# A change to a kernel

A Trainium2 kernel in Tile for eight cores. Each change is traced through the code before it is run; then its result is given, and at the end why.

## The reference

~~~python
import numpy as np
import jax
import jax.numpy as jnp
def _softmax(x, axis=-1):
    return jax.nn.softmax(x, axis=axis)
def _gelu(x):
    return jax.nn.gelu(x, approximate=True)
def _silu(x):
    return jax.nn.silu(x)
def _sigmoid(x):
    return jax.nn.sigmoid(x)
def _layernorm(x, axis=-1, eps=1e-05):
    m = jnp.mean(x, axis=axis, keepdims=True)
    v = jnp.var(x, axis=axis, keepdims=True)
    return (x - m) / jnp.sqrt(v + eps)
def _scatter_add(tgt, idx, src, axis=0):
    return tgt.at[idx].add(src)
def _segment_sum(src, seg, n):
    return jax.ops.segment_sum(src, seg, n)
kernel_name = 'mk_macaron_d1_jaxref_r8_813a41'
def setup_float32(seed: int=0):
    np.random.seed(seed)
    _w = jnp.asarray
    def _L0_attn_setup():
        import jax, jax.numpy as jnp
        import numpy as np
        HIDDEN = 128
        HEADS = 16
        HEAD_DIM = HIDDEN // HEADS
        B, S = (4, 256)
        key = jax.random.key(0)
        ks = jax.random.split(key, 10)
        scale = 1.0 / np.sqrt(HIDDEN)
        def lin(k):
            return jax.random.uniform(k, (HIDDEN, HIDDEN), jnp.float32, -scale, scale)
        return {'x': jax.random.normal(ks[0], (B, S, HIDDEN), jnp.float32), 'Wq': lin(ks[1]), 'bq': jnp.zeros((HIDDEN,), jnp.float32), 'Wk': lin(ks[2]), 'bk': jnp.zeros((HIDDEN,), jnp.float32), 'Wv': lin(ks[3]), 'bv': jnp.zeros((HIDDEN,), jnp.float32), 'Wo': lin(ks[4]), 'bo': jnp.zeros((HIDDEN,), jnp.float32), 'head_mask': jnp.ones((HEADS,), jnp.float32)}
    _L0_attn_in = _L0_attn_setup()
    def _L0_ffn_setup():
        import jax, jax.numpy as jnp
        import numpy as np
        B, S, D = (1, 256, 128)
        E, K, F = (8, 2, 176)
        NS = 2
        SCALE = 2.5
        def _swiglu_mlp(x, wg, wu, wd):
            return jax.nn.silu(x @ wg) * (x @ wu) @ wd
        key = jax.random.key(0)
        ks = jax.random.split(key, 8)
        s = 0.02
        return {'hidden_states': jax.random.normal(ks[0], (B, S, D), jnp.float32), 'gate_w': jax.random.normal(ks[1], (E, D), jnp.float32) * s, 'w_gate': jax.random.normal(ks[2], (E, D, F), jnp.float32) * s, 'w_up': jax.random.normal(ks[3], (E, D, F), jnp.float32) * s, 'w_down': jax.random.normal(ks[4], (E, F, D), jnp.float32) * s, 'sw_gate': jax.random.normal(ks[5], (D, F * NS), jnp.float32) * s, 'sw_up': jax.random.normal(ks[6], (D, F * NS), jnp.float32) * s, 'sw_down': jax.random.normal(ks[7], (F * NS, D), jnp.float32) * s}
    _L0_ffn_in = _L0_ffn_setup()
    _d = {'L0_attn_x': _L0_attn_in['x'], 'L0_attn_Wq': _L0_attn_in['Wq'], 'L0_attn_bq': _L0_attn_in['bq'], 'L0_attn_Wk': _L0_attn_in['Wk'], 'L0_attn_bk': _L0_attn_in['bk'], 'L0_attn_Wv': _L0_attn_in['Wv'], 'L0_attn_bv': _L0_attn_in['bv'], 'L0_attn_Wo': _L0_attn_in['Wo'], 'L0_attn_bo': _L0_attn_in['bo'], 'L0_attn_head_mask': _L0_attn_in['head_mask'], 'L0_ffn_gate_w': _L0_ffn_in['gate_w'], 'L0_ffn_w_gate': _L0_ffn_in['w_gate'], 'L0_ffn_w_up': _L0_ffn_in['w_up'], 'L0_ffn_w_down': _L0_ffn_in['w_down'], 'L0_ffn_sw_gate': _L0_ffn_in['sw_gate'], 'L0_ffn_sw_up': _L0_ffn_in['sw_up'], 'L0_ffn_sw_down': _L0_ffn_in['sw_down']}
    _x0 = _d['L0_attn_x']
    _d['L0_attn_x'] = jax.random.normal(jax.random.fold_in(jax.random.key(0), 1), (16, 512, 128), dtype=_x0.dtype)
    del _x0
    return _d
def reference_float32(L0_attn_x, L0_attn_Wq, L0_attn_bq, L0_attn_Wk, L0_attn_bk, L0_attn_Wv, L0_attn_bv, L0_attn_Wo, L0_attn_bo, L0_attn_head_mask, L0_ffn_gate_w, L0_ffn_w_gate, L0_ffn_w_up, L0_ffn_w_down, L0_ffn_sw_gate, L0_ffn_sw_up, L0_ffn_sw_down):
    def _L0_attn_ref(x, Wq, bq, Wk, bk, Wv, bv, Wo, bo, head_mask):
        import jax, jax.numpy as jnp
        import numpy as np
        HIDDEN = 128
        HEADS = 16
        HEAD_DIM = HIDDEN // HEADS
        B, S = (4, 256)
        b, s, _ = x.shape
        q = (x @ Wq.T + bq).reshape(b, s, HEADS, HEAD_DIM)
        k = (x @ Wk.T + bk).reshape(b, s, HEADS, HEAD_DIM)
        v = (x @ Wv.T + bv).reshape(b, s, HEADS, HEAD_DIM)
        attn = jnp.einsum('bqhd,bkhd->bhqk', q, k) / np.sqrt(HEAD_DIM).astype(np.float32)
        attn = jax.nn.softmax(attn, axis=-1)
        attn = attn * head_mask[None, :, None, None]
        out = jnp.einsum('bhqk,bkhd->bqhd', attn, v).reshape(b, s, HIDDEN)
        return out @ Wo.T + bo
    def _L0_ffn_ref(hidden_states, gate_w, w_gate, w_up, w_down, sw_gate, sw_up, sw_down):
        import jax, jax.numpy as jnp
        import numpy as np
        B, S, D = (1, 256, 128)
        E, K, F = (8, 2, 176)
        NS = 2
        SCALE = 2.5
        def _swiglu_mlp(x, wg, wu, wd):
            return jax.nn.silu(x @ wg) * (x @ wu) @ wd
        identity = hidden_states
        x = hidden_states.reshape(-1, hidden_states.shape[-1])
        T = x.shape[0]
        logits = x.astype(jnp.float32) @ gate_w.astype(jnp.float32).T
        scores = jax.nn.softmax(logits, axis=-1)
        topk_w, topk_i = jax.lax.top_k(scores, K)
        topk_w = topk_w / (topk_w.sum(-1, keepdims=True) + 1e-20) * SCALE
        combine = jnp.zeros((T, E), jnp.float32).at[jnp.arange(T)[:, None], topk_i].set(topk_w)
        g = jax.nn.silu(jnp.einsum('td,edf->etf', x, w_gate)) * jnp.einsum('td,edf->etf', x, w_up)
        expert_out = jnp.einsum('etf,efd->etd', g, w_down)
        y = jnp.einsum('te,etd->td', combine, expert_out).astype(x.dtype)
        y = y.reshape(identity.shape)
        return y + _swiglu_mlp(identity, sw_gate, sw_up, sw_down)
    x = L0_attn_x
    x = x + 0.5 * _L0_ffn_ref(_layernorm(x, axis=-1), L0_ffn_gate_w, L0_ffn_w_gate, L0_ffn_w_up, L0_ffn_w_down, L0_ffn_sw_gate, L0_ffn_sw_up, L0_ffn_sw_down)
    x = x + _L0_attn_ref(_layernorm(x, axis=-1), L0_attn_Wq, L0_attn_bq, L0_attn_Wk, L0_attn_bk, L0_attn_Wv, L0_attn_bv, L0_attn_Wo, L0_attn_bo, L0_attn_head_mask)
    x = x + 0.5 * _L0_ffn_ref(_layernorm(x, axis=-1), L0_ffn_gate_w, L0_ffn_w_gate, L0_ffn_w_up, L0_ffn_w_down, L0_ffn_sw_gate, L0_ffn_sw_up, L0_ffn_sw_down)
    return x
_drawn_inputs = setup_float32
def setup_float32(seed=0):
    import zlib
    import numpy as np
    out = dict(_drawn_inputs(seed))
    spreads = {'L0_attn_bq': (0.0, 0.8),
     'L0_attn_bk': (0.0, 0.8),
     'L0_attn_bv': (0.0, 0.1),
     'L0_attn_bo': (0.0, 0.1)}
    factors = {'L0_attn_Wq': 5.166,
     'L0_attn_Wk': 5.061,
     'L0_attn_Wv': 3.099,
     'L0_ffn_gate_w': 5.436,
     'L0_ffn_w_gate': 4.739,
     'L0_ffn_w_up': 4.699,
     'L0_ffn_w_down': 4.7,
     'L0_ffn_sw_gate': 5.903,
     'L0_ffn_sw_up': 5.89,
     'L0_ffn_sw_down': 5.904}
    for name, (base, spread) in spreads.items():
        noise = np.random.default_rng([zlib.crc32(name.encode()), seed]).standard_normal(out[name].shape)
        drawn = base * np.exp(spread * noise) if base else spread * noise
        out[name] = jnp.asarray(drawn.astype(out[name].dtype))
    for name, factor in factors.items():
        out[name] = (out[name] * factor).astype(out[name].dtype)
    return out
def setup_inputs():
    return {k: jnp.asarray(v).astype(jnp.bfloat16) for k, v in setup_float32(0).items()}
def reference(**inputs):
    out = reference_float32(**{k: v.astype(jnp.float32) for k, v in inputs.items()})
    return jax.tree.map(lambda v: v.astype(jnp.bfloat16), out)
~~~

## The kernel

This version passes the check below.

~~~python
import concourse.bass as bass
import concourse.tile as tile
from concourse import mybir
from concourse.masks import make_identity
BF = mybir.dt.bfloat16
HF = mybir.dt.float16
F32 = mybir.dt.float32
ACT = mybir.ActivationFunctionType
OP = mybir.AluOpType
AX = mybir.AxisListType
ET = mybir.EngineType
NB = 2
T = 512
NT = 4
D = 128
E = 8
F = 176
NR = 11
NS = 3
SF = 352
NC = NR + NS
Q = 256
SCALE = 8 ** -0.5
KAPPA = 7.1
RC_MIN, RC_MAX = 1e-34, 1e28
CHUNKS = [NR, NR + 1, NR + 2] + list(range(NR))
def input_shard_spec():
    return {"L0_attn_x": (("core_a", "core_b", "hbm"), None, None)}
class K:
    pass
def run(gen):
    for _ in gen:
        pass
class Fill:
    def __init__(self, rate):
        self.rate, self.credit, self.now, self.chains, self.late = rate, 0.0, 0, [], []
    def flush(self):
        late, self.late = self.late, []
        for f in late:
            f()
    def add(self, gen, front=False, want=None):
        c = K()
        c.gen, c.last = gen, self.now if want is None else self.now - 9
        c.want = next(gen, None) if want is None else want
        if c.want is not None:
            self.chains.insert(0, c) if front else self.chains.append(c)
    def step(self):
        self.now += 1
        self.heavy = 0
        self.credit = min(self.credit + self.rate, max(2.0, self.rate))
        bank = False
        for c in list(self.chains):
            while c.want is not None:
                flags, wait = c.want
                if self.now - c.last < wait or ("a" in flags and bank) or ("h" in flags and self.credit < 1.0):
                    break
                bank = bank or "a" in flags
                if "h" in flags:
                    self.credit -= 1.0
                    self.heavy += 1
                c.last = self.now
                c.want = next(c.gen, None)
            if c.want is None:
                self.chains.remove(c)
    def drain(self):
        while self.chains:
            self.flush()
            self.step()
        self.flush()
def load_weights(s):
    nc, tc, ins, cp = s.nc, s.tc, s.ins, s.const
    s.xin = [cp.tile([128, NT, D], BF, name=f"xin{b}") for b in range(NB)]
    def load_x(b):
        nc.sync.dma_start(out=s.xin[b][:], in_=ins["L0_attn_x"][b].rearrange("(p t) d -> p t d", t=NT))
    def load(eng, name, shape, src, dt=BF):
        t = cp.tile(shape, dt, name=name)
        eng.dma_start(out=t[:], in_=src)
        return t
    load_x(0)
    s.gw = load(nc.scalar, "gw", [E, D], ins["L0_ffn_gate_w"][:, :])
    s.swg = cp.tile([128, NS * 128], BF, name="swg")
    s.swu = cp.tile([128, NS * 128], BF, name="swu")
    s.swd = cp.tile([128, NS, D], BF, name="swd")
    nc.scalar.dma_start(out=s.swg[:, 0:SF], in_=ins["L0_ffn_sw_gate"][:, :])
    nc.sync.dma_start(out=s.swu[:, 0:SF], in_=ins["L0_ffn_sw_up"][:, :])
    s.wg = load(nc.scalar, "wg", [128, E, F], ins["L0_ffn_w_gate"].rearrange("e d f -> d e f"))
    s.wu = load(nc.sync, "wu", [128, E, F], ins["L0_ffn_w_up"].rearrange("e d f -> d e f"))
    s.raw = {n: load(nc.sync, "raw" + n, [128, 128], ins["L0_attn_" + n][:, :]) for n in ("Wk", "Wq", "Wv", "Wo")}
    s.wd = load(nc.sync, "wd", [128, NR, D], ins["L0_ffn_w_down"].rearrange("e (r j) d -> (e r) j d", j=NR))
    nc.sync.dma_start(out=s.swd[:, 0:2, :], in_=ins["L0_ffn_sw_down"][0:256, :].rearrange("(c p) d -> p c d", p=128))
    nc.sync.dma_start(out=s.swd[0:96, 2, :], in_=ins["L0_ffn_sw_down"][256:352, :])
    s.bpad = {}
    for n in ("bk", "bq"):
        s.bpad[n] = cp.tile([128, 4], BF, name=n + "_pad")
        nc.vector.memset(s.bpad[n][:], 1.0 if n == "bk" else 0.0)
        nc.sync.dma_start(out=s.bpad[n][0:128:4, :], in_=ins["L0_attn_" + n].rearrange("(g i) -> i g", g=4))
    load_x(1)
    def col(name, n):
        return load(nc.sync, name + "_c", [n, 1], ins["L0_attn_" + name].rearrange("(p o) -> p o", o=1))
    s.bq_b, s.bk_b, s.bv_b = col("bq", 128), col("bk", 128), col("bv", 128)
    s.hm_b = col("head_mask", 16)
    s.bo_b = load(nc.sync, "bo_r", [1, 128], ins["L0_attn_bo"].rearrange("(o d) -> o d", o=1))
    s.identh = cp.tile([128, 128], HF, name="identh")
    make_identity(nc, s.identh[:])
    s.ident = cp.tile([128, 128], BF, name="ident")
    nc.vector.tensor_copy(s.ident[:], s.identh[:])
    s.mhalf = cp.tile([128, NT], F32, name="mhalf")
    nc.vector.memset(s.mhalf[:], -0.5)
    s.tb = cp.tile([128, E], F32, name="tb")
    for e in range(E):
        nc.vector.memset(s.tb[:, e:e + 1], -1e-5 * e)
    s.onesq = cp.tile([128, 128], BF, name="onesq")
    nc.vector.memset(s.onesq[:], 1.0)
    s.zero = cp.tile([128, T], BF, name="zero")
    nc.vector.memset(s.zero[:], 0.0)
    nc.vector.memset(s.swg[:, SF:], 0.0)
    nc.vector.memset(s.swu[:, SF:], 0.0)
    nc.vector.memset(s.swd[96:128, 2, :], 0.0)
    s.kp = [cp.tile([128, 4, T], HF, name=f"kp{b}") for b in range(NB)]
    s.qp = [cp.tile([128, 4, T], HF, name=f"qp{b}") for b in range(NB)]
    s.vp = [cp.tile([128, NT, 16, 32], HF, name=f"vp{b}") for b in range(NB)]
    nc.vector.memset(s.vp[0][:], 0.0)
    nc.vector.memset(s.vp[0][:, :, :, 8:9], 1.0)
    nc.gpsimd.memset(s.kp[1][:], 1.0)
    warm(s, 9)
    ps = s.acc([128, 512], BF, "wT_ps")
    nc.tensor.transpose(ps[:, 0:E], s.gw[:], s.ident[0:E, 0:E])
    s.gwT = cp.tile([128, E], BF, name="gwT")
    nc.vector.tensor_copy(s.gwT[:], ps[:, 0:E])
def warm(s, n):
    sp = s.sp.tile([128, 2, T], F32, name="sp")
    for i in range(n):
        s.nc.tensor.matmul(sp[:, i % 2, :], s.onesq[:], s.zero[:], start=True, stop=True)
def clear_pads(s):
    nc, cp = s.nc, s.const
    s.wpad = {}
    for n in ("Wk", "Wq"):
        s.wpad[n] = cp.tile([128, 4, 32, 4], BF, name="pad" + n)
        nc.gpsimd.memset(s.wpad[n][:], 0.0)
    s.selh = cp.tile([16, 128], BF, name="selh")
    nc.gpsimd.memset(s.selh[:], 1.0)
    nc.gpsimd.affine_select(out=s.selh[:], in_=s.selh[:], pattern=[[1, 128]], compare_op=OP.is_ge,
                            fill=0.0, base=0, channel_multiplier=-8)
    nc.gpsimd.affine_select(out=s.selh[:], in_=s.selh[:], pattern=[[-1, 128]], compare_op=OP.is_ge,
                            fill=0.0, base=7, channel_multiplier=8)
    s.wsq = cp.tile([128, 2, 128], BF, name="wsq")
    for i, n in enumerate(("Wk", "Wq")):
        nc.gpsimd.tensor_tensor(s.wsq[:, i, :], s.raw[n][:], s.raw[n][:], OP.mult)
def attn_weights(s):
    nc, cp, raw = s.nc, s.const, s.raw
    ps = s.acc([128, 4, 128], BF, "wT_ps")
    for i, n in enumerate(("Wk", "Wq", "Wv", "Wo")):
        nc.tensor.transpose(ps[:, i, :], raw[n][:], s.ident[:])
    wall = cp.tile([128, 4, 128], BF, name="wall")
    nc.scalar.copy(wall[:], ps[:])
    s.wT = {n: wall[:, i, :] for i, n in enumerate(("Wk", "Wq", "Wv", "Wo"))}
    for n in ("Wk", "Wq"):
        nc.gpsimd.tensor_copy(s.wpad[n][:, :, :, 0], s.wT[n].rearrange("p (g i) -> p g i", g=4))
    yield
    pw = s.acc([128, 512], F32, "ws_ps")
    nc.tensor.matmul(pw[:, 0:256], s.onesq[:], s.wsq[:].rearrange("p a b -> p (a b)"), start=True, stop=True)
    w2 = cp.tile([128, 2], F32, name="w2")
    nc.vector.tensor_reduce(w2[:], pw[:, 0:256].rearrange("p (a b) -> p a b", a=2), AX.X, OP.add)
    pr = cp.tile([128, 1], F32, name="w2p")
    nc.vector.tensor_scalar(pr[:], w2[:, 0:1], w2[:, 1:2], None, OP.mult)
    sh = cp.tile([128, 1], F32, name="shf")
    nc.gpsimd.tensor_tensor(sh[:], pr[:], s.mhalf[:, 0:1], OP.pow)
    yield
    yield
    pm = s.acc([128, 512], F32, "wm_ps")
    nc.tensor.matmul(pm[:, 0:1], s.selh[:], s.hm_b[:], start=True, stop=True)
    hm = cp.tile([128, 1], F32, name="hm")
    nc.vector.tensor_copy(hm[:], pm[:, 0:1])
    s.woT = cp.tile([128, 128], BF, name="woT")
    nc.vector.tensor_scalar(s.woT[:], s.wT["Wo"], hm[:], None, OP.mult)
    yield
    shift = cp.tile([128, 1], F32, name="shift")
    nc.vector.tensor_scalar(shift[:], sh[:], pr[:], -KAPPA / 128 / SCALE, OP.mult, OP.mult)
    row = cp.tile([128, 1], F32, name="shrow")
    nc.vector.tensor_reduce(row[:], s.ident[:, 1:128:32], AX.X, OP.add)
    s.col = cp.tile([128, 1], F32, name="shcol")
    nc.vector.tensor_scalar(s.col[:], row[:], shift[:], None, OP.mult)
    s.bias = {}
    for n, t, c in (("bkp", s.bpad["bk"], 4), ("bqp", s.bpad["bq"], 4), ("bk", s.bk_b, 1), ("bq", s.bq_b, 1)):
        s.bias[n] = cp.tile([128, c], F32, name=n + "_f")
        if n == "bqp":
            nc.vector.tensor_scalar(s.bias[n][:], t[:], s.col[:], None, OP.add)
        else:
            nc.vector.tensor_copy(s.bias[n][:], t[:])
    bvr = cp.tile([128, 128], BF, name="bvr")
    nc.vector.tensor_copy(bvr[:], s.bv_b[:].to_broadcast([128, 128]))
    yield
    pb = s.acc([128, 512], F32, "wb_ps")
    nc.tensor.matmul(pb[:, 0:128], bvr[:], s.woT[:], start=True, stop=False)
    nc.tensor.matmul(pb[:, 0:128], s.onesq[0:1, :], s.bo_b[:], start=False, stop=True)
    s.bfin = cp.tile([128, 128], F32, name="bfin")
    nc.vector.tensor_copy(s.bfin[:], pb[:, 0:128])
    yield
def norm_pair(s, x, t0, xn):
    nc = s.nc
    st = s.work.tile([128, 2, 6], F32, name="ln_st")
    mv = s.work.tile([128, 2, 2], F32, name="ln_mv")
    rs = s.work.tile([128, 2], F32, name="ln_rs")
    for t in range(2):
        nc.vector.bn_stats(st[:, t, :], x[:, t0 + t, :])
    for t in range(2):
        nc.vector.bn_aggr(mv[:, t, :], st[:, t, :])
    nc.vector.tensor_scalar(rs[:], mv[:, :, 1], 1e-5, None, OP.add)
    p = nc.gpsimd.tensor_tensor(rs[:], rs[:], s.mhalf[:, 0:2], OP.pow)
    def apply():
        for t in range(2):
            nc.vector.tensor_scalar(xn[:, t0 + t, :], x[:, t0 + t, :], mv[:, t, 0:1], rs[:, t:t + 1],
                                    OP.subtract, OP.mult)
    return p, apply
def layernorm(s, x, nt):
    xn = s.work.tile([128, NT, D], HF, name="ln_xn")
    parts = [norm_pair(s, x, t0, xn) for t0 in range(0, nt, 2)]
    for _, apply in parts:
        apply()
    return xn, parts[-1][0]
def flip(s, xn, nt, out):
    nc = s.nc
    ps = s.acc([128, NT, 128], HF, "tr_ps")
    for t in range(nt):
        nc.tensor.transpose(ps[:, t, :], xn[:, t, :], s.identh[:])
    nc.vector.tensor_copy(out, ps[:, 0:nt, :].rearrange("p a b -> p (a b)"))
def logits(s, xT, nt):
    nc = s.nc
    sh = [128, nt, E]
    def tl(name, shape, dt=F32):
        return s.work.tile([128, NT] + shape, dt, name=name)[:, 0:nt]
    pl = s.acc([128, NT, E], F32, "rt_ps")[:, 0:nt]
    for t in range(nt):
        nc.tensor.matmul(pl[:, t, :], xT[:, 128 * t:128 * t + 128], s.gwT[:], start=True, stop=True)
    lg = tl("rt_lg", [E])
    nc.vector.tensor_tensor(lg, pl, s.tb[:].unsqueeze(1).to_broadcast(sh), OP.add)
    top = tl("rt_top", [8])
    for t in range(nt):
        nc.vector.max(top[:, t, :], lg[:, t, :])
    dl = tl("rt_dl", [E])
    nc.vector.tensor_tensor(dl, lg, top[:, :, 0:1].to_broadcast(sh), OP.subtract)
    mk = tl("rt_mk", [E])
    nc.vector.tensor_tensor(mk, lg, top[:, :, 1:2].to_broadcast(sh), OP.is_ge)
    return dl, mk
def combine(s, dl, mk, nt):
    nc = s.nc
    sh = [128, nt, E]
    def tl(name, shape, dt=F32):
        return s.work.tile([128, NT] + shape, dt, name=name)[:, 0:nt]
    ex = tl("rt_ex", [E])
    nc.scalar.activation(ex, dl, ACT.Exp)
    em = tl("rt_em", [E])
    nc.vector.tensor_tensor(em, ex, mk, OP.mult)
    s12 = tl("rt_s12", [])
    nc.vector.tensor_reduce(s12, em, AX.X, OP.add)
    z = tl("rt_z", [])
    nc.vector.tensor_reduce(z, ex, AX.X, OP.add)
    dn = tl("rt_dn", [])
    nc.vector.scalar_tensor_tensor(dn, z, 1e-20, s12, OP.mult, OP.add)
    rc = tl("rt_rc", [])
    nc.vector.reciprocal(rc, dn)
    cw = tl("rt_cw", [E])
    nc.vector.scalar_tensor_tensor(cw, em, 2.5, rc.unsqueeze(2).to_broadcast(sh), OP.mult, OP.mult)
    cr = tl("rt_cr", [E, 16], HF)
    nc.gpsimd.tensor_copy(cr, cw.unsqueeze(3).to_broadcast([128, nt, E, 16]))
    return cr
def spread(s, cr, nt, tl, eng):
    nc = s.nc
    pc = tl
    for t in range(nt):
        nc.tensor.matmul(pc[:, 128 * t:128 * t + 128], cr[:, t].rearrange("p e r -> p (e r)"), s.identh[:],
                         start=True, stop=True)
    cb = s.work.tile([128, T], HF, name="rt_cb")
    eng(cb[:, 0:128 * nt], pc[:, 0:128 * nt])
    return cb
def gate_up(s, c, xT, pg, pu):
    nc = s.nc
    wgv = s.wg[:].rearrange("d e (r j) -> d j (e r)", j=NR)
    wuv = s.wu[:].rearrange("d e (r j) -> d j (e r)", j=NR)
    lg = wgv[:, c] if c < NR else s.swg[:, 128 * (c - NR):128 * (c - NR) + 128]
    lu = wuv[:, c] if c < NR else s.swu[:, 128 * (c - NR):128 * (c - NR) + 128]
    nc.tensor.matmul(pg, lg, xT, start=True, stop=True)
    nc.tensor.matmul(pu, lu, xT, start=True, stop=True)
def down(s, h, t, py):
    nc = s.nc
    for k, c in enumerate(CHUNKS):
        lw = s.wd[:, c, :] if c < NR else s.swd[:, c - NR, :]
        nc.tensor.matmul(py, h[:, c, 128 * t:128 * t + 128], lw, start=k == 0, stop=k == NC - 1)
def ffn_fill(s, x, out):
    nc, w = s.nc, s.work
    n = 256
    yield "l", 0
    xn, _ = layernorm(s, x, 2)
    yield "a", 4
    xT = w.tile([128, n], HF, name="ffn_xT")
    flip(s, xn, 2, xT[:])
    yield "a", 2
    dl, mk = logits(s, xT, 2)
    yield "l", 3
    cr = combine(s, dl, mk, 2)
    h = s.hid.tile([128, NC, n], HF, name="ffn_h")
    cb = None
    held = []
    for k, c in enumerate(CHUNKS):
        if k == 5:
            yield "l", 1
            cb = spread(s, cr, 2, s.gu.tile([128, T], F32, name="gu"), nc.vector.tensor_copy)
        yield "h", 0
        gu = s.gu.tile([128, 2, n], F32, name="gu")
        gate_up(s, c, xT[:], gu[:, 0], gu[:, 1])
        def rest(c=c, gu=gu, cb=cb):
            th = w.tile([128, n], HF, name="ffn_th", bufs=3)
            nc.scalar.activation(th[:], gu[:, 0], ACT.Tanh, scale=0.5)
            a = w.tile([128, n], HF, name="ffn_a", bufs=3)
            nc.vector.scalar_tensor_tensor(a[:], th[:], 1.0, gu[:, 0], OP.add, OP.mult)
            nc.vector.tensor_tensor(h[:, c], a[:], gu[:, 1], OP.mult)
            if c < NR:
                held.append(c)
            if cb is not None:
                for c2 in held:
                    nc.gpsimd.tensor_tensor(h[:, c2], h[:, c2], cb[:, 0:n], OP.mult)
                held.clear()
        s.fill.late.append(rest)
    for t in range(2):
        yield "h", 3 - 2 * t
        py = s.gu.tile([128, 2, n], F32, name="gu")
        down(s, h, t, py[:, 0, 0:D])
        nc.vector.scalar_tensor_tensor(out[:, t, :], py[:, 0, 0:D], 0.25, x[:, t, :], OP.mult, OP.add)
def ffn_wide(s, x, out, nt, first):
    nc, w = s.nc, s.work
    n = 128 * nt
    per = T // n
    xn, p = layernorm(s, x, nt)
    if first:
        with s.tc.issue_after(p.ins):
            clear_pads(s)
    xTt = w.tile([128, T], HF, name="ffw_xT")
    xT = xTt[:, 0:n]
    flip(s, xn, nt, xT)
    dl, mk = logits(s, xT, nt)
    h = s.hid.tile([128, NC, n], HF, name=f"ffw_h{nt}", bufs=1)
    groups = [CHUNKS[i:i + per] for i in range(0, NC, per)]
    if per == 2:
        groups = [[11, 12], [13]] + [[2 * i, 2 * i + 1] for i in range(5)] + [[10]]
    ps = {}
    def mm(gi):
        g = groups[gi]
        m = len(g) * n
        if gi % 3 == 2:
            pg, pu = (s.gu.tile([128, T], F32, name="gu")[:, 0:m] for _ in range(2))
        else:
            pt = s.sp.tile([128, 2, T], F32, name="sp")
            pg, pu = pt[:, 0, 0:m], pt[:, 1, 0:m]
        for k, c in enumerate(g):
            gate_up(s, c, xT, pg[:, k * n:(k + 1) * n], pu[:, k * n:(k + 1) * n])
        ps[gi] = pg, pu
    for gi in range(3):
        mm(gi)
    cr = cb = None
    held = []
    for gi, g in enumerate(groups):
        m = len(g) * n
        pg, pu = ps.pop(gi)
        a = w.tile([128, T], HF, name="ffw_a", bufs=3)
        c0 = g[0]
        hv = h[:, c0:c0 + len(g), :]
        av, uv = (v.rearrange("p (k n) -> p k n", n=n) for v in (a[:, 0:m], pu))
        if gi == 0:
            th = w.tile([128, T], HF, name="ffw_th", bufs=3)
            nc.scalar.activation(th[:, 0:m], pg, ACT.Tanh, scale=0.5)
            nc.vector.scalar_tensor_tensor(a[:, 0:m], th[:, 0:m], 1.0, pg, OP.add, OP.mult)
            nc.vector.scalar_tensor_tensor(hv, av, 0.5, uv, OP.mult, OP.mult)
        else:
            if gi == 1:
                cr = combine(s, dl, mk, nt)
            nc.scalar.activation(a[:, 0:m], pg, ACT.Silu)
            if gi % 2 == 0:
                us = w.tile([128, T], HF, name="ffw_u", bufs=3)
                nc.scalar.copy(us[:, 0:m], pu)
                uv = us[:, 0:m].rearrange("p (k n) -> p k n", n=n)
            nc.vector.tensor_tensor(hv, av, uv, OP.mult)
        if gi + 3 < len(groups):
            mm(gi + 3)
        if gi == 4:
            cb = spread(s, cr, nt, s.acc([128, T], F32, "rc_ps"), nc.scalar.copy)
        if c0 < NR:
            held.append((gi, hv, len(g)))
        if cb is not None:
            for i, hv2, lg in held:
                eng = nc.vector if i % 3 == 1 or i > len(groups) - 5 else nc.gpsimd
                eng.tensor_tensor(hv2, hv2, cb[:, 0:n].unsqueeze(1).to_broadcast([128, lg, n]), OP.mult)
            held = []
        yield
    for t in range(nt):
        py = s.sp.tile([128, 2, T], F32, name="sp")
        down(s, h, t, py[:, 0, 0:D])
        nc.vector.scalar_tensor_tensor(out[:, t, :], py[:, 0, 0:D], 0.5, x[:, t, :], OP.mult, OP.add)
        yield
def residual(s, b, x):
    s.nc.gpsimd.tensor_tensor(s.xb[b][:], x, s.bfin[:].unsqueeze(1).to_broadcast([128, NT, D]), OP.add)
def values(s, b, xT):
    nc = s.nc
    pv = s.acc([128, NT, 128], F32, "v_ps")
    for t in range(NT):
        nc.tensor.matmul(pv[:, t, :], xT[:, 128 * t:128 * t + 128], s.wT["Wv"], start=True, stop=True)
    nc.vector.tensor_copy(s.vp[b][:, :, :, 0:8], pv[:].rearrange("p t (h d) -> p t h d", d=8))
def qkv_first(s, xT):
    nc = s.nc
    def group(g):
        pk = s.gu.tile([128, T], F32, name="gu")
        nc.tensor.matmul(pk[:], s.wpad["Wk"][:, g].rearrange("p i o -> p (i o)"), xT[:], start=True, stop=True)
        pq = s.gu.tile([128, T], F32, name="gu")
        nc.tensor.matmul(pq[:], s.wpad["Wq"][:, g].rearrange("p i o -> p (i o)"), xT[:], start=True, stop=True)
        def rest():
            nc.scalar.activation(s.kp[0][:, g, :], pk[:], ACT.Identity, bias=s.bias["bkp"][:, g:g + 1])
            nc.vector.tensor_scalar(s.qp[0][:, g, :], pq[:], s.bias["bqp"][:, g:g + 1], None, OP.add)
        return rest
    group(0)()
    yield "a", 1
    values(s, 0, xT)
    for g in range(1, 4):
        yield "l", 1
        s.fill.late.append(group(g))
def settle(s, x):
    nc = s.nc
    qf = s.qp[1][:].rearrange("p g t -> p (g t)")
    for i in range(4):
        yield "l", 3
        nc.gpsimd.tensor_copy(qf[:, T * i:T * i + T], s.col[:].to_broadcast([128, T]))
    yield "l", 3
    nc.gpsimd.memset(s.vp[1][:, 0:2], 0.0)
    yield "l", 3
    nc.gpsimd.memset(s.vp[1][:, 2:4], 0.0)
    nc.gpsimd.memset(s.vp[1][:, :, :, 8:9], 1.0)
    residual(s, 0, x)
def qkv_second(s, b, half, x):
    nc, w = s.nc, s.work
    cols = slice(256 * half, 256 * half + 256)
    xs = x[:, 2 * half:2 * half + 2, :]
    yield "l", 0
    xn, _ = layernorm(s, xs, 2)
    yield "a", 3
    xT = w.tile([128, 256], HF, name="at_xT2")
    flip(s, xn, 2, xT[:])
    yield "h", 2
    gu = s.gu.tile([128, 2, 256], F32, name="gu")
    kq = w.tile([128, 2, 256], HF, name="at_kq")
    for i, n in enumerate("kq"):
        nc.tensor.matmul(gu[:, i, :], s.wT["W" + n], xT[:], start=True, stop=True)
    for i, n in enumerate("kq"):
        nc.vector.tensor_scalar(kq[:, i, :], gu[:, i, :], s.bias["b" + n][:], None, OP.add)
    for g in range(4):
        for i, pad in enumerate((s.kp[b], s.qp[b])):
            nc.sync.dma_start(out=pad[0:128:4, g, cols], in_=kq[32 * g:32 * g + 32, i, :])
    yield "a", 1
    pv = s.acc([128, 2, 128], F32, "v_ps")
    for t in range(2):
        nc.tensor.matmul(pv[:, t, :], xT[:, 128 * t:128 * t + 128], s.wT["Wv"], start=True, stop=True)
    nc.vector.tensor_copy(s.vp[b][:, 2 * half:2 * half + 2, :, 0:8], pv[:].rearrange("p t (h d) -> p t h d", d=8))
    s.loaded.add((b, half))
    yield "l", 2
    nc.gpsimd.tensor_tensor(s.xb[b][:, 2 * half:2 * half + 2, :], xs,
                            s.bfin[:].unsqueeze(1).to_broadcast([128, 2, D]), OP.add)
def head_out(s, b, qh, g, og, at):
    nc = s.nc
    yield "a", 2
    pt2 = s.acc([128, 2, 4, 32], BF, "tr_ps")
    for t in range(2):
        nc.tensor.transpose(pt2[:, t].rearrange("p j r -> p (j r)"), og[:, 128 * t:128 * t + 128], s.ident[:])
    rc = s.rcs[b][qh][:, g]
    nc.vector.reciprocal(rc, pt2[:, :, :, 8])
    nc.vector.tensor_tensor(at[:].rearrange("p t (g j d) -> p g t j d", g=4, d=8)[:, g],
                            pt2[:, :, :, 0:8], rc.unsqueeze(3).to_broadcast([128, 2, 4, 8]), OP.mult)
def project(s, b, qh, at, out):
    nc = s.nc
    yield "a", 2
    pa = s.acc([128, 2, 128], HF, "tr_ps")
    for t in range(2):
        nc.tensor.transpose(pa[:, t, :], at[:, t, :], s.identh[:])
    aT = s.work.tile([128, Q], HF, name="at_aT")
    nc.vector.tensor_copy(aT[:], pa[:].rearrange("p a b -> p (a b)"))
    yield "a", 2
    pw = s.acc([128, 2, 128], F32, "wo_ps")
    for t in range(2):
        nc.tensor.matmul(pw[:, t, :], aT[:, 128 * t:128 * t + 128], s.woT[:], start=True, stop=True)
    nc.vector.tensor_tensor(out, pw[:], s.xb[b][:, 2 * qh:2 * qh + 2, :], OP.add)
def chain(*gens):
    for g in gens:
        yield from g
def call(f, *args):
    yield "l", 0
    f(*args)
def attend(s, fill, x2, ready):
    nc = s.nc
    tiles = [(b, qh, g, kp2, jp) for b in range(NB) for qh in range(2) for g in range(4)
             for kp2 in range(2) for jp in range(2)]
    sps, pts = {}, {}
    st = K()
    def qk(i):
        b, qh, g, kp2, jp = tiles[i]
        qs = slice(Q * qh, Q * qh + Q)
        assert b == 0 or {(b, 0), (b, 1)} <= s.loaded, i
        sp = s.sp.tile([128, 2, 2, Q], F32, name="sp")
        for k in range(2):
            ks = slice(128 * (2 * kp2 + k), 128 * (2 * kp2 + k) + 128)
            for jj in range(2):
                r = 32 * (2 * jp + jj)
                nc.tensor.matmul(sp[:, jj, k, :], s.kp[b][r:r + 32, g, ks], s.qp[b][r:r + 32, g, qs],
                                 start=True, stop=True)
        sps[i] = sp
    def ex(i):
        pts[i] = s.pp.tile([128, 2, 2, Q], BF, name="pt")
        nc.scalar.activation(pts[i][:], sps.pop(i)[:], ACT.Exp, scale=SCALE)
    def keep():
        for _ in range(max(0, 3 - 2 * fill.heavy)):
            nc.tensor.matmul(st.po[:], s.onesq[:], s.zero[:, 0:Q], start=False, stop=False)
    def pv(i):
        b, qh, g, kp2, jp = tiles[i]
        if kp2 == 0:
            st.po = s.po.tile([128, Q], F32, name="po")
            if g == 0:
                st.at = s.work.tile([128, 2, 128], HF, name="at_at")
        if kp2 == 1:
            keep()
        for k in range(2):
            kt = 2 * kp2 + k
            for j in range(4):
                nc.tensor.matmul(st.po[32 * j:32 * j + 32, :], s.vp[b][:, kt, 4 * g + j, :],
                                 pts[i - 1 + j // 2][:, j % 2, k, :], start=kt == 0, stop=kt == NT - 1)
        pts.pop(i)
        pts.pop(i - 1)
        if kp2 == 1:
            og = s.work.tile([128, Q], BF, name="at_og")
            nc.vector.tensor_copy(og[:], st.po[:])
            c = head_out(s, b, qh, g, og, st.at)
            if g == 3:
                c = chain(c, project(s, b, qh, st.at, x2[b][qh][:]), ready(b, qh))
            fill.add(c, front=g < 3)
    qk(0)
    for i in range(len(tiles)):
        if i + 1 < len(tiles):
            qk(i + 1)
        fill.flush()
        ex(i)
        if i >= 2 and i % 2 == 0:
            pv(i - 1)
        elif i % 4 == 3:
            keep()
        fill.step()
    pv(len(tiles) - 1)
def extremes(s, b, qh):
    i = 2 * b + qh
    r = s.rcs[b][qh][:].rearrange("p g t j -> p (g t j)")
    s.nc.vector.tensor_reduce(s.ext[:, 0, i:i + 1], r, AX.X, OP.max)
    s.nc.vector.tensor_reduce(s.ext[:, 1, i:i + 1], r, AX.X, OP.min)
def shift_flag(s):
    nc, tc = s.nc, s.tc
    w = s.work
    ext = s.ext
    bad = w.tile([128, 8], BF, name="fl_bad")
    nc.vector.tensor_scalar(bad[:, 0:4], ext[:, 0, :], RC_MAX, None, OP.is_gt)
    nc.vector.tensor_scalar(bad[:, 4:8], ext[:, 1, :], RC_MIN, None, OP.is_lt)
    ps = s.acc([128, 8], F32, "fl_ps")
    nc.tensor.matmul(ps[:], s.onesq[:], bad[:], start=True, stop=True)
    mine = s.state.tile([128, 8], BF, name="fl_mine")
    nc.vector.tensor_copy(mine[:], ps[:])
    every = s.state.tile([128, 8, 8], BF, name="fl_every")
    with tc.collective(replica_groups=[list(range(8))], shared_outs=[every[:]], sems=1) as cc:
        (recv,) = cc.sems
        inc = cc.remote_dma_broadcast_einops(every[:], mine[:], remote_sem=recv, repeat="R p f -> S p R f")
        cc.wait_inc(recv, inc, acquire=[every[:]])
    tot = w.tile([1, 1], F32, name="fl_tot")
    nc.vector.tensor_reduce(tot[:], every[0:1].rearrange("p r f -> p (r f)"), AX.X, OP.max)
    cnt = s.state.tile([1, 1], mybir.dt.int32, name="fl_cnt")
    nc.vector.tensor_copy(cnt[:], tot[:])
    s.cnt = cnt
def attention_max(s, b, qh, out):
    nc = s.nc
    w = s.work
    kp, qp, vp = s.kp[b], s.qp[b], s.vp[b]
    at = w.tile([128, 2, 128], HF, name="at_at")
    for t in range(2):
        q0 = Q * qh + 128 * t
        for hd in range(16):
            g, r = hd // 4, 32 * (hd % 4)
            sp = s.sp.tile([128, T], F32, name="sp")
            nc.tensor.matmul(sp[:], qp[r:r + 32, g, q0:q0 + 128], kp[r:r + 32, g, :], start=True, stop=True)
            mx = w.tile([128, 1], F32, name="am_mx")
            nc.vector.tensor_reduce(mx[:], sp[:], AX.X, OP.max)
            ng = w.tile([128, 1], F32, name="am_ng")
            nc.vector.tensor_scalar(ng[:], mx[:], -SCALE, None, OP.mult)
            p = w.tile([128, T], BF, name="am_p")
            den = w.tile([128, 1], F32, name="am_den")
            nc.scalar.activation(p[:], sp[:], ACT.Exp, bias=ng[:], scale=SCALE, accum_out=den[:])
            tp = s.acc([128, NT, 128], BF, "tr_ps")
            for kt in range(NT):
                nc.tensor.transpose(tp[:, kt, :], p[:, 128 * kt:128 * kt + 128], s.ident[:])
            pT = w.tile([128, NT, 128], BF, name="am_pT")
            nc.vector.tensor_copy(pT[:], tp[:])
            po = s.po.tile([128, 8], F32, name="po")
            for kt in range(NT):
                nc.tensor.matmul(po[:], pT[:, kt, :], vp[:, kt, hd, 0:8], start=kt == 0, stop=kt == NT - 1)
            rc = w.tile([128, 1], F32, name="am_rc")
            nc.vector.reciprocal(rc[:], den[:])
            nc.vector.tensor_scalar(at[:, t, 8 * hd:8 * hd + 8], po[:], rc[:], None, OP.mult)
    run(project(s, b, qh, at, out))
def send(s, b, qh):
    nc, tc = s.nc, s.tc
    ev = s.state.tile([128, 8, 2 * D], BF, name=f"ev_{b}_{qh}")
    with tc.collective(replica_groups=[list(range(8))], shared_outs=[ev[:]], sems=1) as cc:
        (recv,) = cc.sems
        inc = cc.remote_dma_broadcast_einops(
            ev[:], s.x3[b][qh][:].rearrange("p t d -> p (t d)"), remote_sem=recv, repeat="R p f -> S p R f")
        cc.wait_inc(recv, inc, acquire=[ev[:]])
    ov = s.outs[0].rearrange("(r b) (p h t) d -> b h p r (t d)", b=NB, h=2, t=2)
    nc.sync.dma_start(out=ov[b, qh], in_=ev[:])
def kernel(tc, ins, outs):
    nc = tc.nc
    s = K()
    s.nc, s.tc, s.ins, s.outs = nc, tc, ins, outs
    s.loaded = set()
    with (
        tc.sbuf_pool(name="const", bufs=1) as const,
        tc.sbuf_pool(name="state", bufs=1) as state,
        tc.sbuf_pool(name="work", bufs=3) as work,
        tc.sbuf_pool(name="hid", bufs=3) as hid,
        tc.sbuf_pool(name="pp", bufs=5) as pp,
        tc.psum_pool(name="spool", bufs=2) as sp,
        tc.psum_pool(name="gupool", bufs=2) as gu,
        tc.psum_pool(name="popool", bufs=1) as po,
        tc.psum_pool(name="accpool", bufs=1) as accp,
    ):
        s.const, s.state, s.work, s.hid, s.pp, s.sp, s.gu, s.po = const, state, work, hid, pp, sp, gu, po
        def acc(shape, dt, name):
            return accp.tile(shape, dt, name=name, tag="acc")
        s.acc = acc
        load_weights(s)
        x1 = [state.tile([128, NT, D], F32, name=f"x1_{b}") for b in range(NB)]
        s.rcs = [[state.tile([128, 4, 2, 4], F32, name=f"rc_{b}_{q}") for q in range(2)] for b in range(NB)]
        s.xb = [state.tile([128, NT, D], F32, name=f"xb_{b}") for b in range(NB)]
        x2 = [[state.tile([128, 2, D], F32, name=f"x2_{b}_{q}") for q in range(2)] for b in range(NB)]
        s.x3 = [[state.tile([128, 2, D], BF, name=f"x3_{b}_{q}") for q in range(2)] for b in range(NB)]
        s.ext = state.tile([128, 2, 4], F32, name="fl_ext")
        def ffn1(b, half):
            sl = slice(2 * half, 2 * half + 2)
            return ffn_fill(s, s.xin[b][:, sl, :], x1[b][:, sl, :])
        def ffn2(b, q):
            return chain(ffn_fill(s, x2[b][q][:], s.x3[b][q][:]), call(send, s, b, q))
        halves = [ffn1(1, half) for half in range(2)]
        wants = [next(h) for h in halves]
        s.fill = fill = Fill(2.0)
        def half_done(half):
            if half:
                fill.rate = 1.0
            fill.add(qkv_second(s, 1, half, x1[1][:]), front=True)
        with tc.manual_schedule(engines={ET.PE, ET.Activation, ET.DVE}):
            wide = ffn_wide(s, s.xin[0][:], x1[0][:], NT, True)
            prep = attn_weights(s)
            for gi in range(NC):
                next(wide)
                if gi in (0, 5, 6, 7, 8, 9, 10):
                    next(prep, None)
                if gi in (9, 11, 12):
                    wants[0] = next(halves[0])
            run(prep)
            fill.add(chain(halves[0], call(half_done, 0)), want=wants[0])
            fill.add(chain(halves[1], call(half_done, 1)), want=wants[1])
            fill.step()
            xn = work.tile([128, NT, D], HF, name="ln_xn")
            parts = []
            for t in range(NT):
                next(wide)
                if t % 2:
                    parts.append(norm_pair(s, x1[0], t - 1, xn)[1])
            parts[0]()
            fill.flush()
            fill.step()
            warm(s, 3)
            parts[1]()
            fill.flush()
            fill.step()
            warm(s, 3)
            xT = work.tile([128, T], HF, name="at_xT")
            flip(s, xn, NT, xT[:])
            fill.flush()
            first = qkv_first(s, xT)
            first_wants = next(first)
            warm(s, 2)
        with tc.manual_schedule(engines={ET.PE, ET.Activation}):
            fill.add(first, front=True, want=first_wants)
            fill.add(settle(s, x1[0][:]))
            def ready(b, qh):
                c = call(extremes, s, b, qh)
                return chain(c, ffn2(b, qh)) if (b, qh) != (1, 1) else iter(())
            attend(s, fill, x2, ready)
            fill.drain()
        with tc.manual_schedule(engines={ET.Activation}):
            for k, _ in enumerate(ffn_wide(s, x2[1][1][:], s.x3[1][1][:], 2, False)):
                if k == 2:
                    extremes(s, 1, 1)
                    shift_flag(s)
        send(s, 1, 1)
        bad = nc.values_load(s.cnt[:], min_val=0, max_val=128)
        with tc.If(bad > 0):
            for b in range(NB):
                for q in range(2):
                    attention_max(s, b, q, x2[b][q][:])
                    s.fill = Fill(1.0)
                    s.fill.add(ffn2(b, q))
                    s.fill.drain()
~~~

## The check

Each version is built for the chip and then run in the instruction-level simulator with its race detector on. The run must end, and the outputs must be finite and agree with the reference within bounds. A version can fail by a data race, a semaphore race, a deadlock, NaN or inf, wrong values, a read of memory that it has not written, or a refusal by the build. The simulator fills memory that was never written with NaN and refuses most reads of bytes that still belong to an earlier tile. Tile gives a tile its slot at its first write; tiles of one tag take their slots in the order in which the code first writes them, while other ready work may be reordered; a deadlock over slots is found when the kernel is built.

## Change 1, to the kernel above

~~~diff
--- before.py
+++ after.py
@@ -128,9 +128,9 @@
     s.gwT = cp.tile([128, E], BF, name="gwT")
     nc.vector.tensor_copy(s.gwT[:], ps[:, 0:E])
 def warm(s, n):
-    sp = s.sp.tile([128, 2, T], F32, name="sp")
-    for i in range(n):
-        s.nc.tensor.matmul(sp[:, i % 2, :], s.onesq[:], s.zero[:], start=True, stop=True)
+    po = s.po.tile([128, T], F32, name="po")
+    for _ in range(n):
+        s.nc.tensor.matmul(po[:], s.onesq[:], s.zero[:], start=True, stop=True)
 def clear_pads(s):
     nc, cp = s.nc, s.const
     s.wpad = {}
@@ -151,51 +151,53 @@
     ps = s.acc([128, 4, 128], BF, "wT_ps")
     for i, n in enumerate(("Wk", "Wq", "Wv", "Wo")):
         nc.tensor.transpose(ps[:, i, :], raw[n][:], s.ident[:])
+    yield
     wall = cp.tile([128, 4, 128], BF, name="wall")
-    nc.scalar.copy(wall[:], ps[:])
+    nc.vector.tensor_copy(wall[:], ps[:])
     s.wT = {n: wall[:, i, :] for i, n in enumerate(("Wk", "Wq", "Wv", "Wo"))}
     for n in ("Wk", "Wq"):
         nc.gpsimd.tensor_copy(s.wpad[n][:, :, :, 0], s.wT[n].rearrange("p (g i) -> p g i", g=4))
     yield
     pw = s.acc([128, 512], F32, "ws_ps")
     nc.tensor.matmul(pw[:, 0:256], s.onesq[:], s.wsq[:].rearrange("p a b -> p (a b)"), start=True, stop=True)
+    yield
     w2 = cp.tile([128, 2], F32, name="w2")
     nc.vector.tensor_reduce(w2[:], pw[:, 0:256].rearrange("p (a b) -> p a b", a=2), AX.X, OP.add)
     pr = cp.tile([128, 1], F32, name="w2p")
     nc.vector.tensor_scalar(pr[:], w2[:, 0:1], w2[:, 1:2], None, OP.mult)
     sh = cp.tile([128, 1], F32, name="shf")
     nc.gpsimd.tensor_tensor(sh[:], pr[:], s.mhalf[:, 0:1], OP.pow)
+    row = cp.tile([128, 1], F32, name="shrow")
+    nc.vector.tensor_reduce(row[:], s.ident[:, 1:128:32], AX.X, OP.add)
+    s.bias = {}
+    for n, t, c in (("bkp", s.bpad["bk"], 4), ("bk", s.bk_b, 1), ("bq", s.bq_b, 1)):
+        s.bias[n] = cp.tile([128, c], F32, name=n + "_f")
+        nc.vector.tensor_copy(s.bias[n][:], t[:])
     yield
+    shift = cp.tile([128, 1], F32, name="shift")
+    nc.vector.tensor_scalar(shift[:], sh[:], pr[:], -KAPPA / 128 / SCALE, OP.mult, OP.mult)
+    s.col = cp.tile([128, 1], F32, name="shcol")
+    nc.vector.tensor_scalar(s.col[:], row[:], shift[:], None, OP.mult)
+    s.bias["bqp"] = cp.tile([128, 4], F32, name="bqp_f")
+    nc.vector.tensor_scalar(s.bias["bqp"][:], s.bpad["bq"][:], s.col[:], None, OP.add)
     yield
+def out_weights(s):
+    nc, cp = s.nc, s.const
+    yield "a", 2
     pm = s.acc([128, 512], F32, "wm_ps")
     nc.tensor.matmul(pm[:, 0:1], s.selh[:], s.hm_b[:], start=True, stop=True)
     hm = cp.tile([128, 1], F32, name="hm")
     nc.vector.tensor_copy(hm[:], pm[:, 0:1])
     s.woT = cp.tile([128, 128], BF, name="woT")
     nc.vector.tensor_scalar(s.woT[:], s.wT["Wo"], hm[:], None, OP.mult)
-    yield
-    shift = cp.tile([128, 1], F32, name="shift")
-    nc.vector.tensor_scalar(shift[:], sh[:], pr[:], -KAPPA / 128 / SCALE, OP.mult, OP.mult)
-    row = cp.tile([128, 1], F32, name="shrow")
-    nc.vector.tensor_reduce(row[:], s.ident[:, 1:128:32], AX.X, OP.add)
-    s.col = cp.tile([128, 1], F32, name="shcol")
-    nc.vector.tensor_scalar(s.col[:], row[:], shift[:], None, OP.mult)
-    s.bias = {}
-    for n, t, c in (("bkp", s.bpad["bk"], 4), ("bqp", s.bpad["bq"], 4), ("bk", s.bk_b, 1), ("bq", s.bq_b, 1)):
-        s.bias[n] = cp.tile([128, c], F32, name=n + "_f")
-        if n == "bqp":
-            nc.vector.tensor_scalar(s.bias[n][:], t[:], s.col[:], None, OP.add)
-        else:
-            nc.vector.tensor_copy(s.bias[n][:], t[:])
     bvr = cp.tile([128, 128], BF, name="bvr")
     nc.vector.tensor_copy(bvr[:], s.bv_b[:].to_broadcast([128, 128]))
-    yield
+    yield "a", 2
     pb = s.acc([128, 512], F32, "wb_ps")
     nc.tensor.matmul(pb[:, 0:128], bvr[:], s.woT[:], start=True, stop=False)
     nc.tensor.matmul(pb[:, 0:128], s.onesq[0:1, :], s.bo_b[:], start=False, stop=True)
     s.bfin = cp.tile([128, 128], F32, name="bfin")
     nc.vector.tensor_copy(s.bfin[:], pb[:, 0:128])
-    yield
 def norm_pair(s, x, t0, xn):
     nc = s.nc
     st = s.work.tile([128, 2, 6], F32, name="ln_st")
@@ -264,15 +266,13 @@
     cr = tl("rt_cr", [E, 16], HF)
     nc.gpsimd.tensor_copy(cr, cw.unsqueeze(3).to_broadcast([128, nt, E, 16]))
     return cr
-def spread(s, cr, nt, tl, eng):
-    nc = s.nc
-    pc = tl
+def spread(s, cr, nt):
+    nc = s.nc
+    pc = s.acc([128, T], F32, "rc_ps")
     for t in range(nt):
         nc.tensor.matmul(pc[:, 128 * t:128 * t + 128], cr[:, t].rearrange("p e r -> p (e r)"), s.identh[:],
                          start=True, stop=True)
-    cb = s.work.tile([128, T], HF, name="rt_cb")
-    eng(cb[:, 0:128 * nt], pc[:, 0:128 * nt])
-    return cb
+    return pc
 def gate_up(s, c, xT, pg, pu):
     nc = s.nc
     wgv = s.wg[:].rearrange("d e (r j) -> d j (e r)", j=NR)
@@ -303,8 +303,9 @@
     held = []
     for k, c in enumerate(CHUNKS):
         if k == 5:
-            yield "l", 1
-            cb = spread(s, cr, 2, s.gu.tile([128, T], F32, name="gu"), nc.vector.tensor_copy)
+            yield "a", 1
+            cb = w.tile([128, n], HF, name="ffn_cb")
+            nc.vector.tensor_copy(cb[:], spread(s, cr, 2)[:, 0:n])
         yield "h", 0
         gu = s.gu.tile([128, 2, n], F32, name="gu")
         gate_up(s, c, xT[:], gu[:, 0], gu[:, 1])
@@ -356,7 +357,9 @@
         ps[gi] = pg, pu
     for gi in range(3):
         mm(gi)
-    cr = cb = None
+    if first:
+        warm(s, 3)
+    cr = cb = pc = None
     held = []
     for gi, g in enumerate(groups):
         m = len(g) * n
@@ -370,19 +373,21 @@
             nc.scalar.activation(th[:, 0:m], pg, ACT.Tanh, scale=0.5)
             nc.vector.scalar_tensor_tensor(a[:, 0:m], th[:, 0:m], 1.0, pg, OP.add, OP.mult)
             nc.vector.scalar_tensor_tensor(hv, av, 0.5, uv, OP.mult, OP.mult)
+            cr = combine(s, dl, mk, nt)
         else:
-            if gi == 1:
-                cr = combine(s, dl, mk, nt)
             nc.scalar.activation(a[:, 0:m], pg, ACT.Silu)
             if gi % 2 == 0:
                 us = w.tile([128, T], HF, name="ffw_u", bufs=3)
                 nc.scalar.copy(us[:, 0:m], pu)
                 uv = us[:, 0:m].rearrange("p (k n) -> p k n", n=n)
             nc.vector.tensor_tensor(hv, av, uv, OP.mult)
+        if gi == 3:
+            pc = spread(s, cr, nt)
+        if gi == 4:
+            cb = w.tile([128, T], HF, name="rt_cb")
+            nc.scalar.copy(cb[:, 0:n], pc[:, 0:n])
         if gi + 3 < len(groups):
             mm(gi + 3)
-        if gi == 4:
-            cb = spread(s, cr, nt, s.acc([128, T], F32, "rc_ps"), nc.scalar.copy)
         if c0 < NR:
             held.append((gi, hv, len(g)))
         if cb is not None:
@@ -425,7 +430,7 @@
     nc = s.nc
     qf = s.qp[1][:].rearrange("p g t -> p (g t)")
     for i in range(4):
-        yield "l", 3
+        yield "l", 2
         nc.gpsimd.tensor_copy(qf[:, T * i:T * i + T], s.col[:].to_broadcast([128, T]))
     yield "l", 3
     nc.gpsimd.memset(s.vp[1][:, 0:2], 0.0)
@@ -653,14 +658,14 @@
             if half:
                 fill.rate = 1.0
             fill.add(qkv_second(s, 1, half, x1[1][:]), front=True)
-        with tc.manual_schedule(engines={ET.PE, ET.Activation, ET.DVE}):
+        with tc.manual_schedule(engines={ET.PE, ET.Activation, ET.DVE, ET.Pool}):
             wide = ffn_wide(s, s.xin[0][:], x1[0][:], NT, True)
             prep = attn_weights(s)
             for gi in range(NC):
                 next(wide)
-                if gi in (0, 5, 6, 7, 8, 9, 10):
+                if gi in (0, 1, 5, 6, 7):
                     next(prep, None)
-                if gi in (9, 11, 12):
+                if gi in (8, 10, 11):
                     wants[0] = next(halves[0])
             run(prep)
             fill.add(chain(halves[0], call(half_done, 0)), want=wants[0])
@@ -688,7 +693,7 @@
             warm(s, 2)
         with tc.manual_schedule(engines={ET.PE, ET.Activation}):
             fill.add(first, front=True, want=first_wants)
-            fill.add(settle(s, x1[0][:]))
+            fill.add(chain(out_weights(s), settle(s, x1[0][:])))
             def ready(b, qh):
                 c = call(extremes, s, b, qh)
                 return chain(c, ffn2(b, qh)) if (b, qh) != (1, 1) else iter(())
~~~

### Trace

1. Hunks, in order.
- `warm`: filler matmuls move from tag `sp` to tag `po` (one bank).
- `attn_weights`: `wall` is now copied by DVE, there are extra yields, and the bias work moves earlier. `out_weights` is a new generator for `woT`, `bvr` and `bfin` (tag `acc`).
- `spread`: now writes an `acc` tile and returns it.
- `ffn_fill`: the k == 5 point becomes `"a", 1`, with a new tile `ffn_cb`.
- `ffn_wide`: `warm(s, 3)` is added, `combine` moves to gi 0, `spread` to gi 3 and the copy to gi 4.
- `settle`: the four copies wait 2 instead of 3.
- `kernel`: Pool becomes manual in the first block, the prep trips become (0, 1, 5, 6, 7) and the half trips (8, 10, 11). `settle` is chained behind `out_weights`.

2. PSUM: `spool` 2 x 2 banks, `gupool` 2, `popool` 1, `accpool` 1, which is 8. A [128, 512] F32 `po` is exactly 2 KiB, one bank. `warm`'s matmuls all have start=True. Later `st.po` groups start with `start=kt == 0` in each quadrant, which clears that bank and quadrant as the Trainium skill's PSUM page states, so stale bits do no harm. SBUF grows by `ffn_cb`, 3 x 512 B, which is small.

3. Does `acc` (one slot) get two tiles held across each other in the first block? `wT_ps` is written after gi 0 and read after gi 1, with no `acc` use in wide's gi 1. `pc` is written in gi 3 and copied in gi 4; no prep trip lies between. `ws_ps` is written after gi 5 and read after gi 6, with the half trips only from 8. In the second wide, `fl_ps` comes at k == 2, before gi 3. The held spans do not interleave.

4. Does anything read a moved name early? `qkv_first` needs `bkp` and `bqp`; `bqp` is written by prep's fifth trip at gi 7. `s.col` is from the same trip. `woT` and `bfin` now come from the fill, so their readers depend on the fill's order. So do `settle`'s writes to `qp[1]` and `vp[1]`, which `qkv_second` later fills in part. That order is code order, decided by `Fill.step`, and has to be run.

5. Start of the fill. H0 and H1 are the two `ffn1` halves. H0 has been advanced to `("l", 3)`, H1 to `("l", 0)`.
- now=1: H0 does combine, k0, k1 (credit 2); H1 does its layernorm and waits on `("a", 4)`.
- now=2: H0 k2, k3. now=3: H0 k4, then `("a", 1)`.
- Then F (`qkv_first`) goes in front with `("a", 1)`, and O (`out_weights` then `settle`) at the back with `("a", 2)`, last=3. In `attend`, trip i steps to now=4+i.

6. First trips, one "a" per step because of `bank`.
- 4: F takes the bank (values of batch 0); H0 is blocked.
- 5: H0 spread, k5, k6.
- 6: H0 k7, k8; H1 flip.
- 7: H0 k9, k10; O passes its first "a" (`woT`).
- 8: H0 k11, k12; H1 logits, then `("l", 3)`.
- 9: `pv(3)` at i=4 added a `head_out` in front with last=7, so it takes the bank; O is blocked. H0 k13, then `("h", 3)`.
- 10: O writes `bfin` and enters `settle` with `("l", 2)`, last=10.
- 11: H1 combine, k0, k1.

7. Middle trips.
- 12: H0 down t0; H1 k2; O copy 0 into `qp[1]`.
- 13: H0 down t1, then `half_done(0)` puts Q0 = `qkv_second(1, 0)` at the front, last=13; H1 k3. The second `head_out` has the bank.
- 14: Q0 layernorm, then `("a", 3)`; H1 k4; O copy 1.
- 15: H1 spread, k5, k6.
- 16: H1 k7, k8; O copy 2.
- 17: the third `head_out` (added at i=12, last=15) takes the bank, so Q0 is blocked; H1 k9, k10.
- 18: Q0 flip, then `("h", 2)`; H1 k11, k12; O copy 3, then `("l", 3)`, last=18.
- 19: H1 k13.
- 20: Q0 projects and issues its DMAs into `qp[1]`. All four `settle` copies came by 18, so `qp[1]` is in the right order. Q0 then waits on `("a", 1)`, last=20.

8. Is the first `vp[1]` memset written before Q0's values? At now=21 both are due: Q0 has 21-20 ≥ 1, O has 21-18 ≥ 3. `for c in list(self.chains)` visits Q0 first, since it was inserted with `front=True`, and O follows H1. The only newer chain is the g == 3 `head_out`, appended at the back at i=16, so the bank is free for Q0. Code order is therefore `nc.vector.tensor_copy(s.vp[b][:, 2 * half:2 * half + 2, :, 0:8], ...)` with b=1, half=0, and then `nc.gpsimd.memset(s.vp[1][:, 0:2], 0.0)`.

9. Both touch the same bytes, so Tile orders the memset after the copy. There is no race; the values of key tiles 0 and 1 of batch 1 become zero and nothing rewrites them. Before the change `settle` was added at now=3 with waits of 3: copies at 6, 9, 12, 15 and this memset at 18, ahead of the values. The two bank waits of `out_weights` use up that margin.

10. Effect: at 24 the second memset runs and column 8 is set to 1.0 over all of `vp[1]`, so denominators are whole while numerators lack half the keys. Batch 1 of every core gets an attention output without 256 of its 512 keys. Everything is finite. The reciprocals stay in range, so the `tc.If` path is not taken.

11. Remaining places. The second `vp[1]` memset at 24 precedes Q1's values: Q1 is added at 23, layernorm at 24, flip no sooner than 27. `xb[0]` is written at 24, and the first `project` reaches its add at 26 or later. The `s.loaded` assert falls at i=31 (now 34 before its step), while Q1's values come near 30, so it holds. `woT` (7) and `bfin` (10) precede all their readers.

12. Ranking: the one fault found is fixed in the code order and so is certain on every schedule: the late memset of `vp[1][:, 0:2]`. The forecast is a clean build and a run that ends with finite but wrong outputs for the second batch of each core.

Verdict before the run: it gives wrong values (chance of passing: 4 in 100).

### Result

The version gave wrong values.

~~~text
AssertionError: relative error 2.490895e-01 > 2e-2
assert 0.24908950918216446 < 0.02
~~~

## Trying a fix

Step 9 found this fault: the memset of `vp[1][:, 0:2]` lands after the values of `qkv_second` in batch 1. The 0.24908950918216446 against 0.02 is that loss. The clear must come first; the head of `settle` supplies that, clear of its waits.

~~~diff
--- before.py
+++ after.py
@@ -429,10 +429,9 @@
 def settle(s, x):
     nc = s.nc
+    nc.gpsimd.memset(s.vp[1][:, 0:2], 0.0)
     qf = s.qp[1][:].rearrange("p g t -> p (g t)")
     for i in range(4):
         yield "l", 2
         nc.gpsimd.tensor_copy(qf[:, T * i:T * i + T], s.col[:].to_broadcast([128, T]))
-    yield "l", 3
-    nc.gpsimd.memset(s.vp[1][:, 0:2], 0.0)
     yield "l", 3
     nc.gpsimd.memset(s.vp[1][:, 2:4], 0.0)
~~~

The clear now runs at now=10, directly after `bfin`, and the values come at 21. The four `qp[1]` copies keep steps 12 to 18, ahead of the DMAs at 20. The second memset, column 8 and `residual` move from 24 to 21, still behind `bfin` and ahead of the second half and `project`. No tile or bank is added. The remaining risk is a second fault masked by the large error, which seems small. Chance of passing: 92 in 100.

The patched version passed the check.

The pass confirms the cause and shows no second fault behind the error. It does not show the margins, and the patched version was not run on a chip. The patch cures the fault and keeps the rest of the change; it gives up only the delay before the first clear. The order of the `qp[1]` copies (last at 18) and the DMAs at 20 still rests on step counts; running those copies before the waits of `out_weights` would widen it.

## Why change 1 failed

The deciding rule is Tile's: overlapping writes to one tile by two different engines keep the order in which the code issues them, and Tile's semaphores enforce it, so a wrong order is carried out without a race. Before change 1 a single step protected these lines: the memset came at 18 and the half-0 values at 19, with no bank waits ahead of `settle`. A chip would lose the same values, since the wrong order is built into the program.

The trace in hindsight. Steps 5 to 8 decided it, and their schedule up to the tie at 21 holds on a recount. Step 9's earlier times (6, 9, 12, 15, 18) hold too; the values there fell at 19, which the step left out. Step 11's 24 for the second memset, 27 for the second half's flip and 34 before the assert's step agree with the code; in the patched version that memset moves to 21. The pass settles that the build and race detector accept the moved `acc` uses and the `po` filler. Step 10's claim that the `tc.If` path stays untaken rests on data, and neither run shows it.

To carry over. When work is put ahead of a buffer's clearing in a cooperatively stepped queue, recount the step of the clear and of the first real write to those bytes, including which chain is visited first in a tied step.
